# A change to a kernel

A Trainium2 kernel in raw Bass. Each change is traced through the code before it is run; then its result is given, and at the end why.

## The inputs

From the reference program:

~~~python
kernel_name = 'mk_adaln_d1_jaxref_r8_f4c3df'
~~~

The reference program's inputs, by name, type and shape:

~~~text
L0_attn_x: float32 [8, 512, 128]
L0_attn_Wq: float32 [128, 256]
L0_attn_Wk: float32 [128, 256]
L0_attn_Wv: float32 [128, 256]
L0_attn_Wo: float32 [256, 128]
L0_ffn_W_r: float32 [128, 128]
L0_ffn_W_k: float32 [128, 128]
L0_ffn_W_v: float32 [128, 128]
L0_ffn_mu_r: float32 [128]
L0_ffn_mu_k: float32 [128]
L0_c: float32 [8, 128]
L0_wmod: float32 [128, 768]
~~~

## The kernel

This version passes the check below. Parts that the changes do not touch are left out, as marked.

~~~python
from contextlib import ExitStack
import concourse.bass as bass
from concourse import mybir
F32 = mybir.dt.float32
BF16 = mybir.dt.bfloat16
ALU = mybir.AluOpType
ACT = mybir.ActivationFunctionType
AX_X = mybir.AxisListType.X
P = 128
HEADS = 16
HD = 16
GH = 4
STEPS = HEADS // GH
SLOTS = 12
UNITS = SLOTS * STEPS
ST, SQ = 2, 3
PARTS = 3
Q_PARTS = (0, 1, 2, 0, 1, 0)
K_PARTS = (0, 0, 0, 1, 1, 2)
BLOCK_RUNS = ((0, 3), (3, 5), (5, 6))
STACK = HD * len(Q_PARTS)
SHIFTED = STACK + PARTS
VW = 32
MASKED = -1.0e30
LOWEST = -3.0e38
SCALE = float((HD // 2) ** -0.5)
EPS = 1e-5
SPARE = {
# ... lines 29 to 32 left out
}
ORDER = list(SPARE)
TURNS = {f"OT{g}": (g, 2, -1) for g in range(STEPS)}
UNIT_AT = {**TURNS, **SPARE}
PV_SLOT = 6
COPY_SLOT = 10
GATE_SLOTS = ((0, 6), (1, 0), (1, 6), (2, 0))
P1_BLOCKS = (((3, 0),), ((2, 0),), ((0, 0), (1, P)))
LOOP_FIRST, LAG = 2, 2
def build(nc, x, cond_mod, qk_weights, weights, out):
    B, N, C = x.shape
    TT = N // P
    assert C == P and TT == 4 and qk_weights.shape[1] == 2 * HEADS * HD
    LOOP_END = B - 2
    FIRST, LAST = -1, B + 1
    KB = [0]
    for kb in range(TT):
        KB.append(KB[-1] + N - kb * P)
    PROB = KB[TT]
    with ExitStack() as ctx:
        def sb(name, shape, dt=F32):
            return ctx.enter_context(nc.sbuf_tensor(name, shape, dt))
        def sem(name):
            return ctx.enter_context(nc.semaphore(name))
        q_stack = sb("q_stack", [P, STEPS, GH, N], BF16)
        k_stack = sb("k_stack", [P, STEPS, GH, N], BF16)
        probs = sb("probs", [P, 2, GH, PROB])
        v_ones = sb("v_ones", [P, TT, HEADS, VW])
# ... lines 61 to 87 left out
        wvT_gated = sb("wvT_gated", [P, C])
        cond_wm = sb("cond_wm", [P, B + 6 * C])
        condT = cond_wm[:, 0:B]
        wm = cond_wm[:, B:B + 6 * C]
        tanh_c = sb("tanh_c", [P, B])
        silu_c = sb("silu_c", [P, B])
        silu_b = sb("silu_b", [P, B, P])
        mod_T = sb("mod_T", [P, 4, B])
        gates = sb("gates", [P, B, 2, C])
        gate_sign = sb("gate_sign", [P, 2, 2 * C])
        gate_size = sb("gate_size", [P, 2, 2 * C])
        mu_not = sb("mu_not", [P, 2])
        ident_f = sb("ident_f", [P, P])
        ident_b = sb("ident_b", [P, P], BF16)
        causal = sb("causal", [P, N])
        max_row = sb("max_row", [P, 2, GH, TT])
        max_rest = sb("max_rest", [P, GH, TT])
# ... lines 105 to 113 left out
        st_bank = [ctx.enter_context(nc.psum_tensor(f"st{i}", [P, N], F32)) for i in range(ST)]
        sq_bank = [ctx.enter_context(nc.psum_tensor(f"sq{i}", [P, N], F32)) for i in range(SQ)]
        po_bank = ctx.enter_context(nc.psum_tensor("po", [P, N], F32))
        spare = [ctx.enter_context(nc.psum_tensor(f"spare{i}", [P, N], F32)) for i in range(2)]
        scratch = nc.dram_tensor("stacks_dram", [2, 2, len(Q_PARTS), 2, HD, GH, N], BF16).ap()
# ... lines 119 to 134 left out
        read = {u: sem(f"{u}_read") for u in UNIT_AT}
        hi_done = {u: sem(f"{u}_hi") for u in ("Q0", "K0", "Q1", "K1")}
        mid_done = {u: sem(f"{u}_mid") for u in ("Q0", "K0", "Q1", "K1")}
        lo_done = {u: sem(f"{u}_lo") for u in ("Q0", "K0", "Q1", "K1")}
# ... lines 139 to 144 left out
        rstd_done = [sem(f"rstd_done{i}") for i in range(2)]
# ... lines 146 to 158 left out
        s_cond = sem("s_cond")
        s_qk = sem("s_qk")
        s_w = sem("s_w")
        s_const = sem("s_const")
        s_tanh = sem("s_tanh")
        s_silu = sem("s_silu")
        s_silub = sem("s_silub")
        s_setup_pe = sem("s_setup_pe")
        s_mod = sem("s_mod")
        s_gate_units = sem("s_gate_units")
        s_gates = sem("s_gates")
        s_zero = sem("s_zero")
        s_ones = sem("s_ones")
        WRITES = 2 * len(BLOCK_RUNS)
        def works(b):
            return 0 <= b < B
        def taken(t):
            return min(max(t - LAG, 0), LOOP_END - LOOP_FIRST)
        def left(t, db, n):
            return UNITS * (t + db - taken(t)) + n
        def group_at(g, lag):
            return (g - lag) // STEPS, (g - lag) % STEPS
        def spare_at(g, slot, t):
            return [u for u in UNIT_AT if UNIT_AT[u][:2] == (g, slot) and works(t + UNIT_AT[u][2])]
        def bank_of(u):
            return po_bank if u in TURNS else spare[ORDER.index(u) % 2]
        def user_before(u, t):
            i, dt = ORDER.index(u), 0
            while t + dt >= FIRST:
                i -= 2
                if i < 0:
                    i, dt = i + len(ORDER), dt - 1
                v = ORDER[i]
                if works(t + dt + SPARE[v][2]):
                    return v, dt + SPARE[v][2]
            return None
        def apart(eng):
            eng.sem_inc(passed[eng.engine], 1)
        def iterations(eng, body):
            for t in range(FIRST, LOOP_FIRST):
                body(t, t)
            with eng.Fori(LOOP_FIRST, LOOP_END) as tv:
                body(LOOP_FIRST, tv)
            for t in range(LOOP_END, LAST + 1):
                body(t, t)
        block = ctx.enter_context(nc.Block())
        @block.sync
        def _(sp):
# ... lines 207 to 210 left out
            def stack_group(t, tv, db, g):
                sp.wait_ge(saved[g // 2], 16 * WRITES * (tv + db + 1))
                apart(sp)
                if works(t + db - 1):
                    sp.wait_ge(stack_used, STEPS * (tv + db - 1) + g + 1)
                for i, stack in enumerate((q_stack, k_stack)):
                    sp.dma_start(stack[0:STACK, g, :, :].rearrange("p h n -> p (h n)"),
                                 scratch[i, g // 2, :, g % 2].rearrange("s d h n -> s d (h n)")
                                 ).then_inc(stacked[g], 16)
            def load_shifts(t, tv, g):
                db, pg = group_at(g, 1)
                if not works(t + db):
                    return
                sp.wait_ge(read[f"MT{g}"], tv + db + 1)
                n = GH * TT
                for i in range(PARTS):
                    sp.dma_start(q_stack[STACK + i:STACK + i + 1, pg, :, :].rearrange("o h (q n) -> o (h q) n", n=P),
                                 shift_T[i * n:(i + 1) * n, pg % 2, :]).then_inc(shift_loaded[pg], 16)
# ... lines 229 to 242 left out
            def body(t, tv):
                for g in range(STEPS):
# ... lines 245 to 254 left out
                    if g == 0 and works(t - 1):
                        if works(t - 2):
                            sp.wait_ge(read["WO"], tv - 1)
                            apart(sp)
                        sp.dma_start(x_res[:, :, :], x[tv - 1].rearrange("(t p) c -> p t c", p=P)
# ... lines 260 to 271 left out
            sp.wait_ge(stored, 16 * B)
            for h in range(2):
                sp.wait_ge(saved[h], 16 * WRITES * B)
        @block.tensor
        def _(pe):
            pe.wait_ge(s_silu, 1)
            for i, j in enumerate((0, 1, 3, 4)):
                last = nc.tensor.matmul(st_bank[1][:, i * B:(i + 1) * B], lhsT=wm[:, j * C:(j + 1) * C],
                                        rhs=silu_c[:, :], start=True, stop=True)
            last.then_inc(s_setup_pe, 1)
            pe.wait_ge(s_const, 1)
            def gate_unit(n):
                pe.wait_ge(s_silub, 1)
                if n:
                    pe.wait_ge(s_gates, n)
                for b in (2 * n, 2 * n + 1):
                    for i, j in enumerate((2, 5)):
                        at = (b % 2) * 2 * C + i * C
                        last = nc.tensor.matmul(po_bank[:, at:at + C], lhsT=silu_b[:, b, :],
                                                rhs=wm[:, j * C:(j + 1) * C], start=True, stop=True)
                last.then_inc(s_gate_units, 1)
            def p2_unit(t, tv, g, slot):
                db, pg = group_at(g, 2)
                if not works(t + db):
                    return
                h, j = divmod(slot, 3)
                if slot == 0:
                    pe.wait_ge(shift_loaded[pg], 48 * (tv + db + 1))
                unit = SLOTS * pg + slot
                if t + db == 0 and unit == 0:
                    pe.wait_ge(s_mod, 4)
                if UNITS * (t + db) + unit >= ST:
                    pe.wait_ge(exp_done, left(t, db, unit - ST + 1))
                ps = st_bank[slot % ST]
                for kb, at in (((0, 0),), ((1, 0),), ((2, 0), (3, 2 * P)))[j]:
                    last = nc.tensor.matmul(ps[:, at:at + N - kb * P],
                                            lhsT=k_stack[0:SHIFTED, pg, h, kb * P:(kb + 1) * P],
                                            rhs=q_stack[0:SHIFTED, pg, h, kb * P:N], start=True, stop=True)
                last.then_inc(st_ready, 1)
            def p1_unit(t, tv, g, slot):
                if not works(t):
                    return
                h, j = divmod(slot, 3)
                if slot == 0:
                    pe.wait_ge(stacked[g], 16 * 2 * (tv + 1))
                unit = SLOTS * g + slot
                if UNITS * t + unit >= SQ:
                    pe.wait_ge(max_done, left(t, 0, unit - SQ + 1))
                ps = sq_bank[slot % SQ]
                for qb, at in P1_BLOCKS[j]:
                    end = at + (qb + 1) * P
                    if slot == SLOTS - 1 and qb and works(t + group_at(g, 2)[0]):
                        last.then_inc(stack_used, 1)
                    last = nc.tensor.matmul(ps[:, at:end], lhsT=q_stack[0:STACK, g, h, qb * P:(qb + 1) * P],
                                            rhs=k_stack[0:STACK, g, h, 0:(qb + 1) * P], start=True, stop=True)
                last.then_inc(sq_ready, 1)
            def pv_block(t, tv, g, kb):
                db, pg = group_at(g, 3)
                if not works(t + db):
                    return
                if kb == 0:
                    if works(t - 1):
                        pe.wait_ge(read[f"OT{g}"], tv)
                    elif pg == 0:
                        pe.wait_ge(s_gates, B // 2)
                    pe.wait_ge(read["V1" if pg >= 2 else "V0"], tv + db + 1)
                pe.wait_ge(masked, TT * (STEPS * (tv + db) + pg) + kb + 1)
                for h in range(GH):
                    last = nc.tensor.matmul(po_bank[h * VW:(h + 1) * VW, kb * P:N],
                                            lhsT=v_ones[:, kb, pg * GH + h, :],
                                            rhs=probs[:, pg % 2, h, KB[kb]:KB[kb + 1]],
                                            start=kb == 0, stop=kb == TT - 1)
                if kb == TT - 1:
                    last.then_inc(po_ready, 1)
            def spare_unit(u, t, tv):
                g, _, db = UNIT_AT[u]
                b1 = tv + db + 1
                before = user_before(u, t) if u in SPARE else None
                if before:
                    pe.wait_ge(read[before[0]], tv + before[1] + 1)
                ps = bank_of(u)
                if u.startswith("OT"):
                    pe.wait_ge(out_t_ready, STEPS * (tv + db) + g + 1)
                    for i in range(TT):
                        last = nc.tensor.transpose(ps[:, i * P:(i + 1) * P], out_t[:, i * P:(i + 1) * P],
                                                   ident_f[:, :])
                elif u in ("HT", "H2T"):
                    pe.wait_ge(norm_done if u == "HT" else x1_norm_done, b1)
                    src = x_norm if u == "HT" else x1_norm
                    for i in range(TT):
# ... lines 362 to 368 left out
                elif u[0] in "QK" and u[1] in "01":
                    half = int(u[1])
                    if t == FIRST:
                        pe.wait_ge(s_qk, 16)
                    pe.wait_ge(read["HT"], b1)
                    i = 0 if u[0] == "Q" else 1
                    last = nc.tensor.matmul(ps[:, :], lhsT=w_qk[:, i, half * P:(half + 1) * P], rhs=hT[:, :],
# ... lines 376 to 407 left out
                elif u == "KV":
                    pe.wait_ge(k_act_done, b1)
                    pe.wait_ge(wv_gated_done, b1)
                    for i in range(TT):
                        last = nc.tensor.matmul(ps[:, i * P:(i + 1) * P], lhsT=k_act[:, i * P:(i + 1) * P],
                                                rhs=wvT_gated[:, :], start=True, stop=True)
                last.then_inc(ready[u], 1)
            def body(t, tv):
                for g in range(STEPS):
                    for slot in range(SLOTS):
# ... lines 418 to 425 left out
                        if slot == SQ - 1:
                            db, pg = group_at(g, 1)
                            if works(t + db):
                                if not works(t):
                                    pe.wait_ge(max_done, left(t, db, SLOTS * (pg + 1)))
                                pe.sem_inc(maxes_seen, 1)
                        if t == 0 and (g, slot) in GATE_SLOTS:
                            gate_unit(GATE_SLOTS.index((g, slot)))
                        for u in spare_at(g, slot, t):
                            spare_unit(u, t, tv)
                        if PV_SLOT <= slot < PV_SLOT + TT:
                            pv_block(t, tv, g, slot - PV_SLOT)
                if t == LOOP_FIRST:
                    pe.sem_inc(exp_done, -UNITS)
                    pe.sem_inc(max_done, -UNITS)
            iterations(pe, body)
        @block.scalar
        def _(act):
            act.wait_ge(s_cond, 16)
            nc.scalar.activation(tanh_c[:, :], condT[:, :], ACT.Tanh, scale=0.5).then_inc(s_tanh, 1)
            def exp_unit(t, tv, g, slot):
                db, pg = group_at(g, 2)
                if not works(t + db):
                    return
                h, j = divmod(slot, 3)
                if slot == 0 and STEPS * (t + db) + pg >= 2:
                    act.wait_ge(po_ready, STEPS * (tv + db) + pg - 1)
                act.wait_ge(st_ready, left(t, db, SLOTS * pg + slot + 1))
                lo, hi = (KB[0], KB[1], KB[2], KB[4])[j:j + 2]
                nc.scalar.activation(probs[:, pg % 2, h, lo:hi], st_bank[slot % ST][:, 0:hi - lo], ACT.Exp,
                                     scale=SCALE).then_inc(exp_done, 1)
            def copy_out(t, tv, g):
                db, pg = group_at(g, 3)
                if not works(t + db):
                    return
                if STEPS * (t + db) + pg > 0:
                    act.wait_ge(ready[f"OT{(pg - 1) % STEPS}"], tv + db + (1 if pg else 0))
                act.wait_ge(po_ready, STEPS * (tv + db) + pg + 1)
                nc.scalar.copy(out_t[:, :], po_bank[:, :]).then_inc(out_t_ready, 1)
            def mixture_start(t, tv, i):
                if i == 1:
                    act.wait_ge(read["H2T"], tv - 1)
                    if t == LAG:
                        act.wait_ge(s_zero, 2)
                if works(t - 3):
                    act.wait_ge(mixed_done, 2 * (tv - 2) - i)
                nc.scalar.activation(shift_tmp[:, i, :], h2T[:, 0:N], ACT.Copy, scale=mu_not[:, i:i + 1]
                                     ).then_inc(mixture_half, 1)
            def copy_hT(t, tv):
                act.wait_ge(read["HT"], tv + 1)
                if works(t - 1):
                    act.wait_ge(ready["V1"], tv)
                nc.scalar.copy(hT_v[:, :], hT[:, :]).then_inc(hTv_done, 1)
            def spare_read(u, t, tv):
                g, _, db = UNIT_AT[u]
                b1 = tv + db + 1
                ps = bank_of(u)
                if u in ("H2T", "HT"):
                    act.wait_ge(ready[u], b1)
                    dst, i = (hT[:, :], 0) if u == "HT" else (h2T[:, 1:1 + N], 2)
                    if u == "HT":
                        act.wait_ge(s_mod, 4)
                        if works(t):
                            act.wait_ge(hTv_done, tv + 1)
                    elif works(t - 3):
                        act.wait_ge(mixed_done, 2 * (tv - 2))
                    b = bass.ds(tv + db, 1)
                    nc.scalar.activation(dst, ps[:, :], ACT.Identity, bias=mod_T[:, i, b],
                                         scale=mod_T[:, i + 1, b]).then_inc(read[u], 1)
                elif u.startswith("MT"):
                    act.wait_ge(ready[u], b1)
                    _, pg = group_at(g, 1)
                    if STEPS * (t + db) + pg >= 2:
                        sg, sdb = (pg - 2) % STEPS, db + (pg - 2) // STEPS
                        act.wait_ge(shift_loaded[sg], 48 * (tv + sdb + 1))
                    nc.scalar.copy(shift_T[:, pg % 2, :], ps[0:PARTS * GH * TT, 0:P // 2].bitcast(BF16)
                                   ).then_inc(read[u], 1)
                elif u == "KT":
                    act.wait_ge(ready[u], b1)
                    if works(t - 3):
                        act.wait_ge(k_act_done, tv - 2)
                    nc.scalar.activation(k_relu[:, :], ps[:, :], ACT.Relu).then_inc(read[u], 1)
                elif u[0] in "QK" and u[1] in "01":
                    half = int(u[1])
                    act.wait_ge(ready[u], b1)
                    if works(t):
                        act.wait_ge(saved[half], 16 * WRITES * (tv + 1))
                    nc.scalar.copy(parts[:, 0 if u[0] == "Q" else 1, half, 0, :], ps[:, :]
                                   ).then_inc(hi_done[u], 1)
                elif u == "R":
                    act.wait_ge(ready[u], b1)
                    if works(t - 3):
                        act.wait_ge(read["KV"], tv - 2)
                    nc.scalar.activation(tanh_r[:, :], ps[:, :], ACT.Tanh, scale=0.5).then_inc(read[u], 1)
                elif u in ("V0", "V1"):
                    half = int(u[1])
                    act.wait_ge(ready[u], b1)
                    if t == 0 and half == 0:
                        act.wait_ge(s_ones, 1)
                    hh = HEADS // 2
                    dst = v_ones[:, :, half * hh:(half + 1) * hh, 0:HD]
                    nc.scalar.copy(dst, ps[:, :].rearrange("p (t h d) -> p t h d", t=TT, d=HD)
                                   ).then_inc(read[u], 1)
                elif u in ("OB0", "OB1"):
                    half = int(u[2])
                    act.wait_ge(ready[u], b1)
                    if works(t - 2):
                        act.wait_ge(ready["WO"], tv - 1)
                    nc.scalar.copy(o_feat[:, half, :], ps[:, :]).then_inc(read[u], 1)
            def body(t, tv):
                for g in range(STEPS):
                    for slot in range(SLOTS + 1):
# ... lines 538 to 540 left out
                            exp_unit(t, tv, g, slot)
                        if g == 0 and slot == 1 and works(t):
                            copy_hT(t, tv)
                        if slot > 0:
                            for u in spare_at(g, slot - 1, t):
                                spare_read(u, t, tv)
                        if g == 0 and slot in (8, 10) and works(t - 2):
                            mixture_start(t, tv, int(slot == 8))
                if t == LOOP_FIRST:
                    act.sem_inc(st_ready, -UNITS)
            iterations(act, body)
        @block.vector
        def _(dve):
            def own(ins):
                ins.then_inc(dve_own, 1)
                dve.wait_ge(dve_own, 1)
                dve.sem_inc(dve_own, -1)
            def norm_stats(src, i, first):
                for a in (first, first + 1):
                    last = nc.vector.bn_stats(stats[:, i, a, :], src[:, a, :])
                if first:
                    last.then_inc(stats_done, 1)
            def norm_aggr(i):
                dve.wait_ge(stats_done, 1)
                dve.sem_inc(stats_done, -1)
                for a in range(TT):
                    last = nc.vector.bn_aggr(mean_var[:, i, a, :], stats[:, i, a, :])
                last.then_inc(var_done[i], 1)
            nc.vector.memset(h2T[:, 0:1], 0.0).then_inc(s_zero, 1)
            dve.wait_ge(x_loaded, 16)
            norm_stats(x_in, 0, 0)
# ... lines 572 to 574 left out
            own(nc.vector.scalar_tensor_tensor(out=tanh_c[:, :], in0=tanh_c[:, :], scalar=1.0,
                                               in1=condT[:, :], op0=ALU.add, op1=ALU.mult))
            nc.vector.tensor_scalar(silu_c[:, :], tanh_c[:, :], 0.5, None, ALU.mult).then_inc(s_silu, 1)
            dve.wait_ge(s_setup_pe, 1)
            for i in range(4):
                nc.vector.tensor_scalar(mod_T[:, i, :], st_bank[1][:, i * B:(i + 1) * B], float(i % 2), None,
                                        ALU.add).then_inc(s_mod, 1)
            def setup_rest():
                nc.vector.tensor_scalar(silu_b[:, :, :], tanh_c[:, :].unsqueeze(2).to_broadcast([P, B, P]),
                                        0.5, None, ALU.mult).then_inc(s_silub, 1)
                dve.wait_ge(s_w, 16)
                nc.vector.tensor_scalar(mu_not[:, :], mu[:, :], -1.0, 1.0, ALU.mult, ALU.add
                                        ).then_inc(s_zero, 1)
            def gate_read(n):
                dve.wait_ge(s_gate_units, n + 1)
                pair = po_bank[:, :].rearrange("p (b c) -> p b c", b=2)
                own(nc.vector.tensor_scalar(gate_sign[:, :, :], pair, 0.25, None, ALU.max))
                own(nc.vector.scalar_tensor_tensor(out=gate_size[:, :, :], in0=pair, scalar=-1.0,
                                                   in1=gate_sign[:, :, :], op0=ALU.mult, op1=ALU.max))
                own(nc.vector.tensor_scalar(gate_sign[:, :, :], pair, 0.0, 2.0, ALU.is_ge, ALU.mult))
                own(nc.vector.scalar_tensor_tensor(
                    out=gates[:, 2 * n:2 * n + 2, :, :].rearrange("p b a c -> p b (a c)"),
                    in0=gate_sign[:, :, :], scalar=-1.0, in1=gate_size[:, :, :],
                    op0=ALU.add, op1=ALU.mult))
                nc.vector.tensor_scalar(gates[:, 2 * n:2 * n + 2, 1, :], gates[:, 2 * n:2 * n + 2, 1, :],
                                        0.5, None, ALU.mult).then_inc(s_gates, 1)
            def max_unit(t, tv, g, slot):
                h, j = divmod(slot, 3)
                if slot == 0 and STEPS * t + g >= 2:
                    gg = STEPS * t + g - 1
                    dve.wait_ge(shift_ready, STEPS * tv + g - 1)
                    apart(dve)
                dve.wait_ge(sq_ready, left(t, 0, SLOTS * g + slot + 1))
                ps = sq_bank[slot % SQ]
                for qb, at in P1_BLOCKS[j]:
                    row = ps[:, at:at + (qb + 1) * P]
                    last = nc.vector.tensor_tensor_reduce(
                        out=row, in0=row, in1=causal[:, N - (qb + 1) * P:N], scale=1.0, scalar=LOWEST,
                        op0=ALU.add, op1=ALU.max, accum_out=max_row[:, g % 2, h, qb:qb + 1])
                last.then_inc(max_done, 1)
            def norm_apply(src, dst, i, done, b1):
                dve.wait_ge(rstd_done[i], b1)
                for a in range(TT):
                    last = nc.vector.tensor_scalar(dst[:, a, :], src[:, a, :], mean_var[:, i, a, 0:1],
                                                   rstd[:, i, a:a + 1], ALU.subtract, ALU.mult)
                last.then_inc(done, 1)
            def mixture_end(t, tv, i):
                dve.wait_ge(mixture_half, 2 * (tv - 1) - i)
                if works(t - 3):
                    dve.wait_ge(ready["KT" if i else "R"], tv - 2)
                nc.vector.scalar_tensor_tensor(out=mixed[:, i, :], in0=h2T[:, 1:1 + N],
                                               scalar=mu[:, i:i + 1], in1=shift_tmp[:, i, :],
                                               op0=ALU.mult, op1=ALU.add).then_inc(mixed_done, 1)
            def spare_read(u, t, tv):
                g, _, db = UNIT_AT[u]
                b1 = tv + db + 1
                ps = bank_of(u)
                if u.startswith("OT"):
                    dve.wait_ge(ready[u], b1)
                    if g == 0 and works(t - 2):
                        dve.wait_ge(ready["OB1"], tv - 1)
                    o = ps[:, :].rearrange("p (t h w) -> p t h w", t=TT, w=VW)
                    own(nc.vector.reciprocal(denom_inv[:, :, :], o[:, :, :, HD]))
                    dst = o_tok[:, :, g * GH * HD:(g + 1) * GH * HD].rearrange("p t (h d) -> p t h d", d=HD)
                    nc.vector.tensor_tensor(dst, o[:, :, :, 0:HD],
                                            denom_inv[:, :, :].unsqueeze(3).to_broadcast([P, TT, GH, HD]),
                                            ALU.mult).then_inc(read[u], 1)
                    dve.wait_ge(read[u], b1)
                    dve.sem_inc(o_tok_done, 1)
                elif u[0] in "QK" and u[1] in "01":
                    i, half = (0 if u[0] == "Q" else 1), int(u[1])
                    dve.wait_ge(hi_done[u], b1)
                    if half:
                        dve.wait_ge(lo_done[u[0] + "0"], b1)
                    elif works(t):
                        dve.wait_ge(lo_done[u[0] + "1"], tv + 1)
                    nc.vector.tensor_tensor(rest[:, i, :], ps[:, :], parts[:, i, half, 0, :], ALU.subtract
                                            ).then_inc(read[u], 1)
                    dve.wait_ge(read[u], b1)
                    nc.vector.tensor_copy(parts[:, i, half, 1, :], rest[:, i, :]).then_inc(mid_done[u], 1)
                elif u == "WO":
                    dve.wait_ge(ready[u], b1)
                    dve.wait_ge(xres_loaded, 16 * b1)
                    if works(t - 2):
                        dve.wait_ge(y_done, tv - 1)
                    nc.vector.tensor_tensor(x1[:, :, :], ps[:, :].rearrange("p (t c) -> p t c", t=TT),
                                            x_res[:, :, :], ALU.add).then_inc(read[u], 1)
                    dve.wait_ge(read[u], b1)
                    norm_stats(x1, 1, 0)
                    norm_stats(x1, 1, 2)
                elif u == "KV":
                    dve.wait_ge(ready[u], b1)
                    dve.wait_ge(read["R"], b1)
                    if works(t - 3):
                        dve.wait_ge(y_done, tv - 2)
                    nc.vector.scalar_tensor_tensor(out=rkv[:, :, :],
                                                   in0=tanh_r[:, :].rearrange("p (t c) -> p t c", t=TT),
                                                   scalar=1.0, in1=ps[:, :].rearrange("p (t c) -> p t c", t=TT),
                                                   op0=ALU.add, op1=ALU.mult).then_inc(read[u], 1)
            def body(t, tv):
                for g in range(STEPS):
                    for slot in range(SLOTS + 1):
# ... lines 677 to 691 left out
                            if slot == 1:
                                if works(t - 3):
                                    dve.wait_ge(ready["H2T"], tv - 2)
                                norm_apply(x1, x1_norm, 1, x1_norm_done, tv - 1)
                            elif slot in (9, 11):
                                mixture_end(t, tv, int(slot == 9))
                        if t == 0 and (g, slot - 1) in GATE_SLOTS:
                            gate_read(GATE_SLOTS.index((g, slot - 1)))
                        if slot > 0:
                            for u in spare_at(g, slot - 1, t):
                                spare_read(u, t, tv)
                        if g == STEPS - 1 and slot == 10 and works(t - 1):
                            norm_aggr(1)
                    if t == FIRST and g == 2:
                        setup_rest()
                if t == LOOP_FIRST:
                    dve.sem_inc(sq_ready, -UNITS)
            norm_apply(x_in, x_norm, 0, norm_done, 1)
            iterations(dve, body)
        @block.gpsimd
        def _(pool):
            def own(ins):
                ins.then_inc(pool_own, 1)
                pool.wait_ge(pool_own, 1)
                pool.sem_inc(pool_own, -1)
            own(nc.gpsimd.memset(minus_half[:, :], -0.5))
# ... lines 718 to 726 left out
            def shift_rows(t, tv, g):
# ... lines 728 to 730 left out
                b = pg % 2
                pool.wait_ge(maxes_seen, STEPS * (tv + db) + pg + 1)
                apart(pool)
                own(nc.gpsimd.tensor_scalar(shift[:, b, 0, :].rearrange("p (h q) -> p h q", q=TT),
# ... lines 735 to 743 left out
            def mask_probs(t, tv, g, kbs):
                db, pg = group_at(g, 3)
                if not works(t + db):
                    return
                if kbs[0] == 0:
                    pool.wait_ge(exps_seen, STEPS * (tv + db) + pg + 1)
                    apart(pool)
                for kb in kbs:
                    d = probs[:, pg % 2, :, KB[kb]:KB[kb] + P]
                    nc.gpsimd.affine_select(out=d, in_=d, compare_op=ALU.is_ge, fill=0.0, base=0,
                                            pattern=[[0, GH], [1, P]], channel_multiplier=-1
                                            ).then_inc(masked, 1)
            def inverse_std(i, b1):
                pool.wait_ge(var_done[i], b1)
                apart(pool)
                own(nc.gpsimd.tensor_scalar(var_eps[:, i, :], mean_var[:, i, :, 1], EPS, None, ALU.add))
                nc.gpsimd.tensor_tensor(rstd[:, i, :], var_eps[:, i, :], minus_half[:, :], ALU.pow
                                        ).then_inc(rstd_done[i], 1)
            def low_part(t, tv, u):
                i, half = (0 if u[0] == "Q" else 1), int(u[1])
                pool.wait_ge(mid_done[u], tv + 2)
                nc.gpsimd.tensor_tensor(parts[:, i, half, 2, :], rest[:, i, :], parts[:, i, half, 1, :],
                                        ALU.subtract).then_inc(lo_done[u], 1)
            def body(t, tv):
                for g in range(STEPS):
                    mask_probs(t, tv, g, (0,))
                    shift_rows(t, tv, g)
                    mask_probs(t, tv, g, range(1, TT))
                    if g == 3 and works(t + 2):
                        inverse_std(0, tv + 3)
                    if g == 0 and works(t - 1):
                        if t == 1:
                            pool.wait_ge(s_gates, B // 2)
                            pool.wait_ge(s_w, 16)
                        if works(t - 2):
                            pool.wait_ge(ready["WO"], tv - 1)
                        nc.gpsimd.tensor_tensor(wo_gated[:, :, :], wo[:, :, :],
                                                gates[:, bass.ds(tv - 1, 1), 0, :].to_broadcast([P, 2, C]),
                                                ALU.mult).then_inc(wo_gated_done, 1)
                    if g == 0 and works(t - 2):
                        if works(t - 3):
                            pool.wait_ge(ready["KV"], tv - 2)
                        nc.gpsimd.tensor_tensor(wvT_gated[:, :], w_rkvT[:, 2, :],
                                                gates[:, bass.ds(tv - 2, 1), 1, :].squeeze(1),
                                                ALU.mult).then_inc(wv_gated_done, 1)
                    if g == 1 and works(t - 2):
                        pool.wait_ge(read["KT"], tv - 1)
                        if works(t - 3):
                            pool.wait_ge(ready["KV"], tv - 2)
                        nc.gpsimd.tensor_tensor(k_act[:, :], k_relu[:, :], k_relu[:, :], ALU.mult
                                                ).then_inc(k_act_done, 1)
# ... lines 795 to 798 left out
                    if g == 2 and works(t - 2):
                        pool.wait_ge(read["KV"], tv - 1)
                        if works(t - 3):
                            pool.wait_ge(stored, 16 * (tv - 2))
                        nc.gpsimd.tensor_tensor(y[:, :, :], rkv[:, :, :], x1[:, :, :], ALU.add
                                                ).then_inc(y_done, 1)
                    if g == STEPS - 1 and works(t - 1):
                        inverse_std(1, tv)
                    if g == STEPS - 1 and t == FIRST:
                        pool.wait_ge(lo_done["K1"], 1)
                        pool.wait_ge(rstd_done[0], 2)
                        own(nc.gpsimd.memset(k_stack[STACK:P, :, :, :], 1.0))
                        nc.gpsimd.memset(v_ones[:, :, :, HD:VW], 1.0).then_inc(s_ones, 1)
            inverse_std(0, 1)
            iterations(pool, body)
def kernel(**inputs):
    import numpy as _np
    import concourse.bacc as _bacc
    from concourse import mybir as _mybir
    from concourse.bass_utils import run_bass_kernel_spmd as _run
    a = {name: _np.asarray(v) for name, v in inputs.items()}
    def by_channel(w):
        return w.reshape(w.shape[0], STEPS, GH, HD).transpose(0, 1, 3, 2).reshape(w.shape)
    layout = {
        "x": a["L0_attn_x"],
        "cond_mod": _np.concatenate([a["L0_c"].T, a["L0_wmod"]], axis=1),
        "qk_weights": _np.concatenate([by_channel(a["L0_attn_Wq"]), by_channel(a["L0_attn_Wk"])], axis=1),
        "weights": _np.concatenate([a["L0_attn_Wv"], a["L0_attn_Wo"][:P], a["L0_attn_Wo"][P:],
                                    a["L0_ffn_W_r"].T, a["L0_ffn_W_k"].T, a["L0_ffn_W_v"].T,
                                    a["L0_ffn_mu_r"][:, None], a["L0_ffn_mu_k"][:, None]], axis=1),
    }
    nc = _bacc.Bacc("TRN2", target_bir_lowering=False, num_devices=1)
    arrays, args = {}, []
    for name, v in layout.items():
        v = _np.ascontiguousarray(v)
        arrays[f"in_{name}_dram"] = v
        args.append(nc.dram_tensor(f"in_{name}_dram", v.shape, _mybir.dt.from_np(v.dtype), kind="ExternalInput").ap())
    args.append(nc.dram_tensor("out_0_dram", a["L0_attn_x"].shape, _mybir.dt.float32, kind="ExternalOutput").ap())
    build(nc, *args)
    r = _run(nc, [arrays], core_ids=[0])
    return r.results[0]["out_0_dram"]
~~~

## The check

Each version is built for the chip and then run in the instruction-level simulator with its race detector on. The run must end, and the outputs must be finite and agree with the reference within bounds. A version can fail by a data race, a semaphore race, a deadlock, NaN or inf, wrong values, a read of memory that it has not written, or a refusal by the build. The simulator fills memory that was never written with NaN and refuses most reads of bytes that still belong to an earlier tile.

## Change 1, to the kernel above

~~~diff
--- before.py
+++ after.py
@@ -36,7 +36,6 @@
 UNIT_AT = {**TURNS, **SPARE}
 PV_SLOT = 6
 COPY_SLOT = 10
-GATE_SLOTS = ((0, 6), (1, 0), (1, 6), (2, 0))
 P1_BLOCKS = (((3, 0),), ((2, 0),), ((0, 0), (1, P)))
 LOOP_FIRST, LAG = 2, 2
 def build(nc, x, cond_mod, qk_weights, weights, out):
@@ -91,11 +90,12 @@
         wm = cond_wm[:, B:B + 6 * C]
         tanh_c = sb("tanh_c", [P, B])
         silu_c = sb("silu_c", [P, B])
-        silu_b = sb("silu_b", [P, B, P])
+        gate_T = sb("gate_T", [P, B, 2])
+        gate_wide = sb("gate_wide", [P, 2 * B, P])
         mod_T = sb("mod_T", [P, 4, B])
         gates = sb("gates", [P, B, 2, C])
-        gate_sign = sb("gate_sign", [P, 2, 2 * C])
-        gate_size = sb("gate_size", [P, 2, 2 * C])
+        gate_sign = sb("gate_sign", [P, 2, B])
+        gate_size = sb("gate_size", [P, 2, B])
         mu_not = sb("mu_not", [P, 2])
         ident_f = sb("ident_f", [P, P])
         ident_b = sb("ident_b", [P, P], BF16)
@@ -162,7 +162,7 @@
         s_const = sem("s_const")
         s_tanh = sem("s_tanh")
         s_silu = sem("s_silu")
-        s_silub = sem("s_silub")
+        s_gate_T = sem("s_gate_T")
         s_setup_pe = sem("s_setup_pe")
         s_mod = sem("s_mod")
         s_gate_units = sem("s_gate_units")
@@ -180,7 +180,11 @@
             return (g - lag) // STEPS, (g - lag) % STEPS
         def spare_at(g, slot, t):
             return [u for u in UNIT_AT if UNIT_AT[u][:2] == (g, slot) and works(t + UNIT_AT[u][2])]
-        def bank_of(u):
+        START_BANK = {"K0": sq_bank[0], "K1": st_bank[0]}
+        gate_bank = (sq_bank[1], sq_bank[2], po_bank, st_bank[1])
+        def bank_of(u, t):
+            if t == FIRST and u in START_BANK:
+                return START_BANK[u]
             return po_bank if u in TURNS else spare[ORDER.index(u) % 2]
         def user_before(u, t):
             i, dt = ORDER.index(u), 0
@@ -189,7 +193,7 @@
                 if i < 0:
                     i, dt = i + len(ORDER), dt - 1
                 v = ORDER[i]
-                if works(t + dt + SPARE[v][2]):
+                if works(t + dt + SPARE[v][2]) and bank_of(v, t + dt) in spare:
                     return v, dt + SPARE[v][2]
             return None
         def apart(eng):
@@ -275,21 +279,18 @@
         @block.tensor
         def _(pe):
             pe.wait_ge(s_silu, 1)
-            for i, j in enumerate((0, 1, 3, 4)):
+            for i, j in enumerate((0, 1, 3, 4, 2, 5)):
                 last = nc.tensor.matmul(st_bank[1][:, i * B:(i + 1) * B], lhsT=wm[:, j * C:(j + 1) * C],
                                         rhs=silu_c[:, :], start=True, stop=True)
             last.then_inc(s_setup_pe, 1)
             pe.wait_ge(s_const, 1)
-            def gate_unit(n):
-                pe.wait_ge(s_silub, 1)
-                if n:
-                    pe.wait_ge(s_gates, n)
-                for b in (2 * n, 2 * n + 1):
-                    for i, j in enumerate((2, 5)):
-                        at = (b % 2) * 2 * C + i * C
-                        last = nc.tensor.matmul(po_bank[:, at:at + C], lhsT=silu_b[:, b, :],
-                                                rhs=wm[:, j * C:(j + 1) * C], start=True, stop=True)
-                last.then_inc(s_gate_units, 1)
+            def gate_units():
+                pe.wait_ge(s_gate_T, 1)
+                for n, bank in enumerate(gate_bank):
+                    for i in range(4):
+                        last = nc.tensor.matmul(bank[:, i * C:(i + 1) * C], lhsT=gate_wide[:, 4 * n + i, :],
+                                                rhs=ident_f[:, :], start=True, stop=True)
+                    last.then_inc(s_gate_units, 1)
             def p2_unit(t, tv, g, slot):
                 db, pg = group_at(g, 2)
                 if not works(t + db):
@@ -298,8 +299,6 @@
                 if slot == 0:
                     pe.wait_ge(shift_loaded[pg], 48 * (tv + db + 1))
                 unit = SLOTS * pg + slot
-                if t + db == 0 and unit == 0:
-                    pe.wait_ge(s_mod, 4)
                 if UNITS * (t + db) + unit >= ST:
                     pe.wait_ge(exp_done, left(t, db, unit - ST + 1))
                 ps = st_bank[slot % ST]
@@ -312,6 +311,9 @@
                 if not works(t):
                     return
                 h, j = divmod(slot, 3)
+                if t == 0 and g == 0 and slot == 0:
+                    pe.wait_ge(s_gates, len(gate_bank))
+                    pe.wait_ge(read["K1"], 1)
                 if slot == 0:
                     pe.wait_ge(stacked[g], 16 * 2 * (tv + 1))
                 unit = SLOTS * g + slot
@@ -332,8 +334,6 @@
                 if kb == 0:
                     if works(t - 1):
                         pe.wait_ge(read[f"OT{g}"], tv)
-                    elif pg == 0:
-                        pe.wait_ge(s_gates, B // 2)
                     pe.wait_ge(read["V1" if pg >= 2 else "V0"], tv + db + 1)
                 pe.wait_ge(masked, TT * (STEPS * (tv + db) + pg) + kb + 1)
                 for h in range(GH):
@@ -346,10 +346,10 @@
             def spare_unit(u, t, tv):
                 g, _, db = UNIT_AT[u]
                 b1 = tv + db + 1
-                before = user_before(u, t) if u in SPARE else None
+                before = user_before(u, t) if u in SPARE and bank_of(u, t) in spare else None
                 if before:
                     pe.wait_ge(read[before[0]], tv + before[1] + 1)
-                ps = bank_of(u)
+                ps = bank_of(u, t)
                 if u.startswith("OT"):
                     pe.wait_ge(out_t_ready, STEPS * (tv + db) + g + 1)
                     for i in range(TT):
@@ -429,10 +429,10 @@
                                 if not works(t):
                                     pe.wait_ge(max_done, left(t, db, SLOTS * (pg + 1)))
                                 pe.sem_inc(maxes_seen, 1)
-                        if t == 0 and (g, slot) in GATE_SLOTS:
-                            gate_unit(GATE_SLOTS.index((g, slot)))
                         for u in spare_at(g, slot, t):
                             spare_unit(u, t, tv)
+                        if t == FIRST and (g, slot) == SPARE["K1"][:2]:
+                            gate_units()
                         if PV_SLOT <= slot < PV_SLOT + TT:
                             pv_block(t, tv, g, slot - PV_SLOT)
                 if t == LOOP_FIRST:
@@ -454,6 +454,11 @@
                 lo, hi = (KB[0], KB[1], KB[2], KB[4])[j:j + 2]
                 nc.scalar.activation(probs[:, pg % 2, h, lo:hi], st_bank[slot % ST][:, 0:hi - lo], ACT.Exp,
                                      scale=SCALE).then_inc(exp_done, 1)
+            def gate_reads():
+                for n, bank in enumerate(gate_bank):
+                    act.wait_ge(s_gate_units, n + 1)
+                    nc.scalar.copy(gates[:, 2 * n:2 * n + 2, :, :].rearrange("p b i c -> p (b i c)"), bank[:, :]
+                                   ).then_inc(s_gates, 1)
             def copy_out(t, tv, g):
                 db, pg = group_at(g, 3)
                 if not works(t + db):
@@ -479,7 +484,7 @@
             def spare_read(u, t, tv):
                 g, _, db = UNIT_AT[u]
                 b1 = tv + db + 1
-                ps = bank_of(u)
+                ps = bank_of(u, t)
                 if u in ("H2T", "HT"):
                     act.wait_ge(ready[u], b1)
                     dst, i = (hT[:, :], 0) if u == "HT" else (h2T[:, 1:1 + N], 2)
@@ -544,6 +549,8 @@
                         if slot > 0:
                             for u in spare_at(g, slot - 1, t):
                                 spare_read(u, t, tv)
+                            if t == FIRST and (g, slot - 1) == SPARE["K1"][:2]:
+                                gate_reads()
                         if g == 0 and slot in (8, 10) and works(t - 2):
                             mixture_start(t, tv, int(slot == 8))
                 if t == LOOP_FIRST:
@@ -579,25 +586,21 @@
             for i in range(4):
                 nc.vector.tensor_scalar(mod_T[:, i, :], st_bank[1][:, i * B:(i + 1) * B], float(i % 2), None,
                                         ALU.add).then_inc(s_mod, 1)
-            def setup_rest():
-                nc.vector.tensor_scalar(silu_b[:, :, :], tanh_c[:, :].unsqueeze(2).to_broadcast([P, B, P]),
-                                        0.5, None, ALU.mult).then_inc(s_silub, 1)
+            def make_gates():
+                raw = st_bank[1][:, 4 * B:6 * B].rearrange("p (i b) -> p i b", i=2)
+                own(nc.vector.tensor_scalar(gate_sign[:, :, :], raw, 0.25, None, ALU.max))
+                own(nc.vector.scalar_tensor_tensor(out=gate_size[:, :, :], in0=raw, scalar=-1.0,
+                                                   in1=gate_sign[:, :, :], op0=ALU.mult, op1=ALU.max))
+                own(nc.vector.tensor_scalar(gate_sign[:, :, :], raw, 0.0, 2.0, ALU.is_ge, ALU.mult))
+                own(nc.vector.scalar_tensor_tensor(out=gate_T[:, :, :].rearrange("p b i -> p i b"),
+                                                   in0=gate_sign[:, :, :], scalar=-1.0, in1=gate_size[:, :, :],
+                                                   op0=ALU.add, op1=ALU.mult))
+                own(nc.vector.tensor_scalar(gate_T[:, :, 1:2], gate_T[:, :, 1:2], 0.5, None, ALU.mult))
+                wide = gate_T[:, :, :].rearrange("p b i -> p (b i)").unsqueeze(2).to_broadcast([P, 2 * B, P])
+                nc.vector.tensor_copy(gate_wide[:, :, :], wide).then_inc(s_gate_T, 1)
                 dve.wait_ge(s_w, 16)
                 nc.vector.tensor_scalar(mu_not[:, :], mu[:, :], -1.0, 1.0, ALU.mult, ALU.add
                                         ).then_inc(s_zero, 1)
-            def gate_read(n):
-                dve.wait_ge(s_gate_units, n + 1)
-                pair = po_bank[:, :].rearrange("p (b c) -> p b c", b=2)
-                own(nc.vector.tensor_scalar(gate_sign[:, :, :], pair, 0.25, None, ALU.max))
-                own(nc.vector.scalar_tensor_tensor(out=gate_size[:, :, :], in0=pair, scalar=-1.0,
-                                                   in1=gate_sign[:, :, :], op0=ALU.mult, op1=ALU.max))
-                own(nc.vector.tensor_scalar(gate_sign[:, :, :], pair, 0.0, 2.0, ALU.is_ge, ALU.mult))
-                own(nc.vector.scalar_tensor_tensor(
-                    out=gates[:, 2 * n:2 * n + 2, :, :].rearrange("p b a c -> p b (a c)"),
-                    in0=gate_sign[:, :, :], scalar=-1.0, in1=gate_size[:, :, :],
-                    op0=ALU.add, op1=ALU.mult))
-                nc.vector.tensor_scalar(gates[:, 2 * n:2 * n + 2, 1, :], gates[:, 2 * n:2 * n + 2, 1, :],
-                                        0.5, None, ALU.mult).then_inc(s_gates, 1)
             def max_unit(t, tv, g, slot):
                 h, j = divmod(slot, 3)
                 if slot == 0 and STEPS * t + g >= 2:
@@ -628,7 +631,7 @@
             def spare_read(u, t, tv):
                 g, _, db = UNIT_AT[u]
                 b1 = tv + db + 1
-                ps = bank_of(u)
+                ps = bank_of(u, t)
                 if u.startswith("OT"):
                     dve.wait_ge(ready[u], b1)
                     if g == 0 and works(t - 2):
@@ -695,18 +698,15 @@
                                 norm_apply(x1, x1_norm, 1, x1_norm_done, tv - 1)
                             elif slot in (9, 11):
                                 mixture_end(t, tv, int(slot == 9))
-                        if t == 0 and (g, slot - 1) in GATE_SLOTS:
-                            gate_read(GATE_SLOTS.index((g, slot - 1)))
                         if slot > 0:
                             for u in spare_at(g, slot - 1, t):
                                 spare_read(u, t, tv)
                         if g == STEPS - 1 and slot == 10 and works(t - 1):
                             norm_aggr(1)
-                    if t == FIRST and g == 2:
-                        setup_rest()
                 if t == LOOP_FIRST:
                     dve.sem_inc(sq_ready, -UNITS)
             norm_apply(x_in, x_norm, 0, norm_done, 1)
+            make_gates()
             iterations(dve, body)
         @block.gpsimd
         def _(pool):
@@ -773,7 +773,7 @@
                         inverse_std(0, tv + 3)
                     if g == 0 and works(t - 1):
                         if t == 1:
-                            pool.wait_ge(s_gates, B // 2)
+                            pool.wait_ge(s_gates, len(gate_bank))
                             pool.wait_ge(s_w, 16)
                         if works(t - 2):
                             pool.wait_ge(ready["WO"], tv - 1)
@@ -804,12 +804,10 @@
                                                 ).then_inc(y_done, 1)
                     if g == STEPS - 1 and works(t - 1):
                         inverse_std(1, tv)
-                    if g == STEPS - 1 and t == FIRST:
-                        pool.wait_ge(lo_done["K1"], 1)
-                        pool.wait_ge(rstd_done[0], 2)
-                        own(nc.gpsimd.memset(k_stack[STACK:P, :, :, :], 1.0))
-                        nc.gpsimd.memset(v_ones[:, :, :, HD:VW], 1.0).then_inc(s_ones, 1)
             inverse_std(0, 1)
+            pool.wait_ge(rstd_done[0], 1)
+            own(nc.gpsimd.memset(k_stack[STACK:P, :, :, :], 1.0))
+            nc.gpsimd.memset(v_ones[:, :, :, HD:VW], 1.0).then_inc(s_ones, 1)
             iterations(pool, body)
 def kernel(**inputs):
     import numpy as _np
~~~

### Trace

1. The diff in order.
- `GATE_SLOTS` goes.
- `silu_b` goes; `gate_T` and `gate_wide` arrive; `gate_sign` and `gate_size` shrink to [P, 2, B].
- `s_silub` becomes `s_gate_T`.
- `START_BANK` puts K0 of t = FIRST in `sq_bank[0]` and K1 in `st_bank[0]`; `gate_bank` names sq1, sq2, po, st1; `bank_of` takes t; `user_before` skips units outside `spare`.
- PE setup makes six products; `gate_units` writes four banks after K1.
- p2 loses the `s_mod` wait, pv loses the `s_gates` wait, and p1 gains waits on `s_gates` and `read["K1"]`.
- ACT gains `gate_reads`.
- DVE swaps `setup_rest` and `gate_read` for `make_gates`, placed before `iterations`.
- Pool waits `len(gate_bank)`; its memsets move ahead of the loop.

2. Sizes. Four `GATE_SLOTS` entries with two batches each, and `s_gates` reaching `B // 2`, give B = 8. Removed per partition: `silu_b` 4096 bytes plus two gate buffers of 2048, so 8192. Added: `gate_wide` 16·128·4 = 8192, `gate_T` 64, and two of 64. Growth is 192 bytes; the total cannot be formed, and the growth is small.

3. Setup products. Index i = 0..5 maps to j = 0,1,3,4,2,5 at columns i·8. mod_T still takes columns 0 to 31. `raw` takes 32 to 47 as "(i b)", so i = 0 is j = 2 and i = 1 is j = 5, matching the old `(2, 5)`. Each product has `start=True, stop=True`; clearing written-bits leaves data alone, so the columns survive.

4. Gate arithmetic. size = max(-raw, max(raw, 0.25)); sign = 2·(raw ≥ 0); gate = (sign − 1)·size, and index 1 is halved. These are the old formulas on a transposed layout. Each rewrite of `gate_sign` or `gate_T` follows an `own`, which waits for the previous instruction, so the Vector read-after-write warning is met. Each instruction has at most one PSUM input (`raw`). The last `own` precedes `tensor_copy(gate_wide, wide)`, whose read of `gate_T` is therefore complete data.

5. Does the product through the identity place values correctly? `lhsT=gate_wide[:, 4n+i, :]` holds gate_T[c, 4n+i] in all 128 columns. Against `ident_f`, out[m, c'] = gate_T[c', 4n+i]: the row broadcast over partitions. For n = 0, i = 0..3 are (b0,0), (b0,1), (b1,0), (b1,1); the copy goes to `gates[:, 0:2]` flattened (b i c), the same order. For n = 3, indexes 12..15 are b6 and b7. Each matmul is 128 columns and four fill one 512-column bank. `ident_f` sits behind PE's `s_const` wait.

6. Could `gate_units` overwrite `st_bank[1]` while mod_T or `raw` is still read? PE waits `s_gate_T`, raised by the DVE copy after the four mod_T reads and after `own` on every raw read. The Trainium skill describes the VectorE queue as strict FIFO, and the raw readers are waited for individually after the mod_T readers. That closes it and stands in for the removed `s_mod` wait in p2.

7. K0 and K1 at FIRST. No earlier unit uses `sq_bank[0]` or `st_bank[0]`: p1 returns at t = −1, and p2 needs t + db ≥ 0. So no wait is needed before the write. Readers: ACT copies, raising `hi_done`, then DVE subtracts after `hi_done`, so the two engines do not meet on the bank.

8. Reuse at t = 0. First p1 is g = 0, slot 0 in sq0, and PE first waits `s_gates` ≥ 4 and `read["K1"]` ≥ 1. `stacked[0]` needs `saved[0]`. Whether that covers K0's final DVE read: `parts` planes 1 and 2 of K0 come from `rest`, written by that very read, so saving all parts implies it is done (the save_half lines are left out, but `WRITES` counts all block runs). p1 slots 1 and 2 use sq1 and sq2, already copied by ACT when `s_gates` = 4. p2 first works at t = 0, g = 2, on st0 and st1, after both waits in PE order. pv first writes po at t = 0, g = 3, also after them. The removed pv wait is covered.

9. Does `user_before` still name the right guard? It steps back two places in ORDER, so parity fixes the spare bank, and it now passes over K0/K1 of FIRST, which are not in that bank. It continues to the previous real user, whose own wait guards the earlier ones. A unit at t = 0 looking to dt = −1 evaluates `bank_of(v, -1)`, and at t = 1 looking back to t = 0 K1 counts again, so the change is confined to FIRST. In the loop t is the Python integer 2, so no dynamic value enters.

10. Deadlock? `make_gates` follows `norm_apply`, which needs Pool's first `inverse_std`, still ahead of the moved memsets. PE setup needs only `s_silu`, and then HT waits `norm_done`. ACT's HT read needs `s_mod` 4, raised before. `gate_units` needs `s_gate_T`, raised before the DVE loop. `gate_reads` follows the K1 read on ACT and needs only PE. PE's t = 0 wait needs ACT and DVE work of FIRST. No cycle there.

11. The moved `dve.wait_ge(s_w, 16)`: DVE now stalls on the weights before Q0 instead of after g = 2 of FIRST. If the weights load were issued only after some DVE product of FIRST, this would hang. The issuing lines are left out; SP's four opening lines come before any body. Not settled, but nothing printed points to such a dependence.

12. Pool memsets. `own` needs `pool_own` at 0, which the preceding `own` restored. `rstd_done[0]` ≥ 1 is met by the tensor_tensor just issued. `k_stack[96:128]` is disjoint from the stack loads into rows 0:96. PE's p2 reads rows 96..98 after `shift_loaded[0]`, a chain through `shift_rows` on Pool, issued after the memset was waited. `v_ones` columns 16:32 are covered by `s_ones`, awaited by ACT before V0, and PE waits `read["V0"]`.

13. Other consumers. Pool's first read of `gates` at t = 1 waits `s_gates` 4; the wvT read at t = 2 follows. `mu_not` still raises `s_zero` to 2. Semaphores `s_gates`, `s_gate_units` and `s_gate_T` only grow, and each is raised by the instructions of one engine alone, in order, so no wait is met by a wrong increment.

14. Weighing. The riskiest new accesses are the borrowed banks at the start of t = 0; `pe.wait_ge(s_gates, len(gate_bank))` with `pe.wait_ge(read["K1"], 1)` closes them. The remaining doubt is the earlier `s_w` wait with its unseen load. The forecast is a pass.

Verdict before the run: it passes the check (chance of passing: 83 in 100).

### Result

The version passed the check.

## Why change 1 passed

A near version failed with a data race:

~~~text
PsumBankConflict: PSUM bank conflict (core 0): PE WRITE(sq0) and the earlier Activation READ(sq0) both use PSUM bank 2, partitions 0-31, and nothing orders them: the earlier instruction is Activation instruction #4 and engine PE is only synchronized with Activation instructions through #2.
Prior Instruction I-2734 : ACT TensorCopy wait:S[K0_ready]>=1 out=[dt.bfloat16@parts_set+3072:[[6144, 128], [1, 512]]] in=[dt.float32@sq0_set:[[512, 128], [1, 512]]]  update:S[K0_hi]++1
[cut]
~~~

From that version to this one:

~~~diff
--- before.py
+++ after.py
@@ -182,5 +182,5 @@
             return [u for u in UNIT_AT if UNIT_AT[u][:2] == (g, slot) and works(t + UNIT_AT[u][2])]
         START_BANK = {"K0": sq_bank[0], "K1": st_bank[0]}
-        gate_bank = (sq_bank[1], sq_bank[2], po_bank, sq_bank[0])
+        gate_bank = (sq_bank[1], sq_bank[2], po_bank, st_bank[1])
         def bank_of(u, t):
             if t == FIRST and u in START_BANK:
~~~

The weakest place is `gate_units()`. On PE it follows the K1 product with only `pe.wait_ge(s_gate_T, 1)`, then writes four whole banks. That wait orders PE behind Vector alone, so each entry of `gate_bank` must be a bank that nobody else still reads.

In the passing version this holds. `sq_bank[1]`, `sq_bank[2]` and `po_bank` have no earlier user. `st_bank[1]` held the setup products, whose only readers are Vector's `mod_T` instructions and the `raw` reads of `make_gates`, all ahead of the copy that raises `s_gate_T`.

The near version listed `sq_bank[0]` instead, which `START_BANK` lends to K0 at FIRST. Its message names the pair: Activation's K0 copy, reading `sq0_set` and raising `K0_hi`, against a PE write to sq0, with PE synchronized with Activation only through #2. Which PE instruction is meant is likely the fourth gate group. K1's own product waits for no K0 read there, since `before` is None outside `spare`. The one-entry swap removes the conflict.

The rule comes from the message; the Trainium skill's PSUM page agrees that engines sharing a bank and quadrant need a semaphore.

Later reuse is held by `pe.wait_ge(s_gates, len(gate_bank))` and `pe.wait_ge(read["K1"], 1)`.

On a chip. No chip run of this version is shown, and a pass in the simulator leaves that open.

The trace in hindsight. Step 6 decided it: `s_gate_T` follows every Vector read of `st_bank[1]`; step 8 closed the later reuse. Step 8 rested K0's last read on the left-out save_half lines, though printed code gives it: Vector's K1 branch waits `lo_done["K0"]`, which Pool raises after `mid_done["K0"]`, itself after K0's subtraction, and `read["K1"]` follows. Step 12 leaned on the partly left-out shift_rows, and step 11 on SP's left-out opening lines; the run settles its doubt, as no hang occurred in the simulator. The trace did not say why the fourth gate bank must not be K0's.

To carry over. When a kernel's start-up borrows PSUM banks, list for each borrowed bank its last reader on every engine, and check that the wait ahead of the new write covers that engine. A wait on Vector's semaphore covers Activation's read only where Vector's own waits had already put it behind that read, directly or through other engines, as `read["K1"]` follows `hi_done["K1"]` and `s_gate_T` follows no K0 copy.
